# A change to a kernel

A Trainium2 kernel in Tile. Each change is traced through the code before it is run; then its result is given, and at the end why.

## The inputs

From the reference program:

~~~python
kernel_name = 'mk_pixart_resid_d2_seqx_r4_76b3ec'
~~~

The reference program's inputs, by name, type and shape:

~~~text
x: float32 [1, 2048, 256]
ctx_1024: float32 [1, 1601, 256]
condB_tau: float32 [1]
fside_BxS2_0: float32 [1, 1601]
condB_pt: float32 [1]
_lenS2: int32 [1]
L0_xcond_Wq: float32 [256, 256]
L0_xcond_bq: float32 [256]
L0_xcond_Wk: float32 [256, 256]
L0_xcond_bk: float32 [256]
L0_xcond_Wv: float32 [256, 256]
L0_xcond_bv: float32 [256]
L0_xcond_Wo: float32 [256, 256]
L0_xcond_bo: float32 [256]
L0_ffn_router_w: float32 [8, 256]
L0_ffn_router_b: float32 [8]
L0_ffn_expert_w: float32 [8, 256, 256]
L0_ffn_expert_b: float32 [8, 256]
L1_xcond_W_a: float32 [256, 256]
L1_xcond_W_c: float32 [256, 512]
L1_ffn_slot_init: float32 [64, 256]
L1_ffn_w1: float32 [512, 128]
L1_ffn_b1: float32 [128]
L1_ffn_w2: float32 [128, 64]
L1_ffn_b2: float32 [64]
L1_ffn_tau: float32 [1]
L1_ffn_Wih: float32 [768, 256]
L1_ffn_Whh: float32 [768, 256]
L1_ffn_bih: float32 [768]
L1_ffn_bhh: float32 [768]
L1_ffn_wq: float32 [256, 64]
L1_ffn_bq: float32 [64]
L1_ffn_wk: float32 [256, 64]
L1_ffn_bk: float32 [64]
L1_ffn_wv: float32 [256, 256]
L1_ffn_bv: float32 [256]
L1_ffn_ln_g: float32 [256]
L1_ffn_ln_b: float32 [256]
L1_ffn_wvp: float32 [256, 256]
L1_ffn_bvp: float32 [256]
L1_ffn_wo: float32 [256, 256]
L1_ffn_bo: float32 [256]
~~~

## The kernel

This version passes the check below. Parts that the changes do not touch are left out, as marked.

~~~python
from contextlib import ExitStack
import numpy as np
import concourse.bass as bass
import concourse.tile as tile
from concourse import mybir
from concourse.masks import make_identity
from concourse._compat import with_exitstack
F32 = mybir.dt.float32
F32R = mybir.dt.float32r
BF16 = mybir.dt.bfloat16
I32 = mybir.dt.int32
AF = mybir.ActivationFunctionType
ALU = mybir.AluOpType
AX = mybir.AxisListType
PSUM = bass.MemoryType.PSUM
P = 128
T = 2048
D = 256
S = 1601
NT = T // P
LB = 512
NLB = T // LB
TPB = LB // P
NS = (S + P - 1) // P
H = 16
E = D // H
HP = 32
NG = 4
NE = 8
NSLOT = 64
NW = 64
NK = NW + 1
EPS = 1e-5
HR, W = 64, 3
ROW_OFF, ROW_SHIFT = W * E, W * E + 2
NROW = 3 * E + 4
VW = E + 1
SP = 1608
# ... lines 39 to 44 stand in the diff
def body(ctx: ExitStack, tc: tile.TileContext, a: dict, out: bass.AP):
    nc = tc.nc
    keep = ctx.enter_context(tc.tile_pool(name="keep", bufs=1))
    work = [ctx.enter_context(tc.tile_pool(name="work", bufs=1))]
    x_sb = keep.tile([P, NT, D], F32, name="x_sb")
    def load(pool, name, cols, engine=None, rows=P, **kw):
        src = a[name]
        n = src.shape[0] // rows
        t = pool.tile([rows, n, cols], F32, name=name + "_sb", **kw)
        (engine or nc.sync).dma_start(t, src.rearrange("(c p) n -> p c n", p=rows))
        return t
    def load_rows(pool, name, rows=P, engine=None):
        t = pool.tile([rows, a[name].shape[0]], F32, name=name + "_b")
        (engine or nc.gpsimd).dma_start(t, a[name].partition_broadcast(rows))
        return t
    ident = keep.tile([P, P], F32, name="ident")
    make_identity(nc, ident)
    mhalf = keep.tile([P, 4], F32, name="mhalf")
    nc.gpsimd.memset(mhalf, -0.5)
    def layer_norm_stats(src, n, rows=P):
        stats = work[0].tile([P, 4, 6], F32, name="ln_stats")
        mv = work[0].tile([P, 4, 2], F32, name="ln_mv")
        for i in range(n):
            nc.vector.bn_stats(stats[:rows, i, :], src[:, i, :])
        for i in range(n):
            nc.vector.bn_aggr(mv[:rows, i, :], stats[:rows, i, :])
        ve = work[0].tile([P, 4], F32, name="ln_ve")
        nc.vector.tensor_scalar_add(ve[:rows, :n], mv[:rows, :n, 1], EPS)
        rstd = work[0].tile([P, 4], F32, name="ln_rstd")
        nc.gpsimd.tensor_tensor(rstd[:rows, :n], ve[:rows, :n], mhalf[:rows, :n], ALU.pow)
        return mv, rstd
    def layer_norm_apply(src, dst, i, stats, rows=P):
        mv, rstd = stats
        nc.vector.tensor_scalar(
            dst[:, i, :], src[:, i, :], mv[:rows, i, 0:1], rstd[:rows, i : i + 1],
            ALU.subtract, ALU.mult,
        )
    def layer_norm(src, dst, n, rows=P):
        stats = layer_norm_stats(src, n, rows)
        for i in range(n):
            layer_norm_apply(src, dst, i, stats, rows)
    def transpose_block(xn, dst, ps_pool, tag):
        for c in range(2):
            ps = ps_pool.tile([P, LB], F32, tag=tag, name="tr_ps")
            for t in range(TPB):
                nc.tensor.transpose(
                    ps[:, t * P : (t + 1) * P], xn[:, t, c * P : (c + 1) * P], ident
                )
            if c == 0:
                nc.vector.tensor_copy(dst[:, c, :], ps)
            else:
                nc.scalar.copy(dst[:, c, :], ps)
    xnT = keep.tile([P, 2, LB], F32, name="xnT")
    ew = keep.tile([P, 2, NE * D], F32, name="expert_wT_sb")
    rw = keep.tile([P, 2, NE], F32, name="router_wT_sb")
    rb = keep.tile([P, NE], F32, name="router_b_b")
    eb = keep.tile([NE, D], F32, name="eb")
    rev = keep.tile([P, 1, NE], F32, name="rev")
    gate_0 = keep.tile([P, TPB, NE], F32, name="gate_0")
    def load_experts():
        nc.sync.dma_start(ew, a["expert_wT"].rearrange("(c p) n -> p c n", p=P))
        nc.sync.dma_start(rw, a["router_wT"].rearrange("(c p) n -> p c n", p=P))
        nc.sync.dma_start(rb, a["router_b"].partition_broadcast(P))
        nc.sync.dma_start(eb, a["expert_b"])
        rev_i = work[0].tile([P, 1, NE], I32, name="rev_i", bufs=1)
        nc.gpsimd.iota(rev_i, pattern=[[0, 1], [-1, NE]], base=NE, channel_multiplier=0)
        nc.vector.tensor_copy(rev, rev_i)
    def route(xT, ps, pool, gate):
        n = gate.shape[1]
        full = [P, n, NE]
        for t in range(n):
            for c in range(2):
                nc.tensor.matmul(
                    ps[:, t, :], xT[:, c, t * P : (t + 1) * P], rw[:, c, :],
                    start=c == 0, stop=c == 1,
                )
        lg = pool.tile([P, TPB, NE], F32, name="r_lg")[:, :n]
        nc.vector.tensor_tensor(lg, ps, rb.unsqueeze(1).to_broadcast(full), ALU.add)
        mx = pool.tile([P, TPB, 1], F32, name="r_mx")[:, :n]
        nc.vector.tensor_reduce(mx, lg, AX.X, ALU.max)
        d = pool.tile([P, TPB, NE], F32, name="r_d")[:, :n]
        nc.vector.tensor_tensor(d, lg, mx.to_broadcast(full), ALU.subtract)
        nc.scalar.activation(d, d, AF.Exp)
        yield
        w = pool.tile([P, TPB, 1], F32, name="r_w")[:, :n]
        nc.vector.tensor_reduce(w, d, AX.X, ALU.add)
        nc.vector.reciprocal(w, w)
        nc.vector.tensor_tensor(d, lg, mx.to_broadcast(full), ALU.is_equal)
        nc.vector.tensor_tensor(d, d, rev.to_broadcast(full), ALU.mult)
        at = pool.tile([P, TPB, 1], F32, name="r_at")[:, :n]
        nc.vector.tensor_reduce(at, d, AX.X, ALU.max)
        nc.vector.tensor_tensor(gate, d, at.to_broadcast(full), ALU.is_equal)
        nc.vector.tensor_tensor(gate, gate, w.to_broadcast(full), ALU.mult)
        yield
    with (
# ... lines 140 to 146 stand in the diff
        kt = [kt_all[:, g] for g in range(NG)]
        v = att.tile([P, NS, H * VW + HP - VW + 1], F32, name="v")
        nq = 3
        qt = [att.tile([P, 2, LB], F32R, name=f"qt{n}") for n in range(nq)]
        ql = [att.tile([P, 2, LB], F32R, name=f"ql{n}") for n in range(nq)]
        hi_lo = [att.tile([P, LB], F32R, name=f"q{w}") for w in ("hi", "lo")]
        kb_all = att.tile([P, NG, 2, SP], BF16, name="kb")
        kb = [kb_all[:, g] for g in range(NG)]
        qb = [att.tile([P, 2, LB], BF16, name=f"qb{n}") for n in range(2)]
        one_two = [att.tile([P, LB], BF16, name=f"qp{w}") for w in range(2)]
        xn = att.tile([P, TPB, D], F32, name="xn")
        def raw(t):
            return t.bitcast(F32) if t.dtype == F32R else t
        k_rows = [dram.tile([P * W, SP], BF16, name=f"k_rows{n}") for n in range(2)]
        q_rows = [
            [
                [dram.tile([P * W, LB], t, name=f"q_rows{b}{n}{t == BF16:d}") for n in range(2)]
                for b in range(2)
            ]
            for t in (F32, BF16)
        ]
        def store_rows(rows, at, t, span=slice(None)):
            dst = rows.rearrange("(p w) s -> p w s", w=W)[:, at, span]
            src = raw(t)[:, span].unsqueeze(1)
            nc.sync.dma_start(dst, src.to_broadcast([P, dst.shape[1], dst.shape[2]]))
        def head_rows(rows, g, h):
            n = 2 * E * W
            at = h * HR * W + (g % 2) * n
            return rows[at : at + n, :].rearrange("(l r) s -> r l s", l=2)
        def fetch_rows(dst, rows, g):
            for h in range(2):
# ... lines 178 to 210 stand in the diff
                nc.vector.tensor_reduce(
                    neg, self.mx.rearrange("p a t c h -> p a t h c"), AX.X, ALU.max,
                    negate=True,
                )
                view = neg.rearrange("p a t h -> p t a h")
                nc.vector.tensor_copy(nsp[:, :, :, :, 0].bitcast(F32R), view)
                nc.vector.tensor_tensor(
                    nsp[:, :, :, :, 1], view, nsp[:, :, :, :, 0], ALU.subtract
                )
            def turned(self):
                q = qt[self.u % nq]
                ps = small()
                nT = att.tile([8, LB], F32, name="nT")
                for t in range(TPB):
                    nc.tensor.transpose(
                        ps[:8, t * P : (t + 1) * P],
                        self.nsp[:, t].rearrange("p a h w -> p (a h w)"), ident,
                    )
                nc.scalar.copy(nT, ps[:8, :])
                for pl in range(2):
                    for h in range(2):
                        r = h * HR + ROW_SHIFT
                        nc.sync.dma_start(
                            raw(q[r : r + 2, pl, :]),
                            nT[(pl * 2 + h) * 2 : (pl * 2 + h) * 2 + 2, :],
                        )
        def first_part(hi, ps, bias):
            nc.scalar.activation(hi, ps, AF.Identity, bias=bias)
        def second_part(lo, hi, ps, bias):
            nc.vector.scalar_tensor_tensor(lo, ps, bias, raw(hi), ALU.add, ALU.subtract)
# ... lines 241 to 247 stand in the diff
            cols = att.tile([P, 7], F32, name="cols")
            d = proj.tile([P, DP], F32, name="d")
            def load_ctx(engine, half, c):
                s0, sn = half * 2 * CH, (2 * CH, S - 2 * CH)[half]
                engine.dma_start(ctxT[:, c, s0 : s0 + sn], ctxT_in[:, c, s0 : s0 + sn])
            def load_x(engine, lb):
                ts = slice(lb * TPB, (lb + 1) * TPB)
                engine.dma_start(x_sb[:, ts, :], x_in[:, ts, :])
            nc.scalar.dma_start(cols, a["cols"])
            wk = load(proj, "WkT_h", D)
            load_ctx(nc.scalar, 0, 1)
            load_ctx(nc.sync, 0, 0)
            load_x(nc.scalar, 0)
            nc.sync.dma_start(d, a["delta"])
            load_ctx(nc.sync, 1, 0)
            load_ctx(nc.scalar, 1, 1)
            wq = load(att, "WqT_h", D, nc.scalar)
            wv = load(proj, "WvT", D)
            bk, bq, bv = cols[:, 0:2], cols[:, 2:4], cols[:, 4:6]
            nc.gpsimd.memset(ctxT[:, :, S:], 0.0)
            nc.gpsimd.memset(qb[1], 1.0)
            for n in range(nq):
                nc.gpsimd.memset(raw(qt[n]), 1.0)
                nc.gpsimd.memset(raw(ql[n]), 0.0)
            tau4 = proj.tile([P, 1], F32, name="tau4")
            nc.vector.tensor_scalar_mul(tau4, cols[:, 6:7], 0.25)
            nc.vector.tensor_scalar_mul(bk, bk, tau4)
            nc.vector.tensor_scalar_mul(wk, wk, tau4)
            pick = x_sb[:, 3 * TPB : 3 * TPB + 2, :].rearrange("p t d -> p (t d)")
            pick = pick.bitcast(BF16).rearrange("p (k l r) -> p k l r", k=4, l=2)
            nc.vector.memset(pick, 0.0)
            picked = pick.rearrange("p k l (h r) -> p k l h r", h=2)
            from_ident = ident.rearrange("p (h r) -> p h r", h=2)
            for k, ws in enumerate(((0, 1), (2,), (0, 2), (1,))):
                for w in ws:
                    for pl in range(2):
                        nc.vector.tensor_copy(
                            picked[:, k, pl, :, w : W * E : W],
                            from_ident[:, :, pl * E : (pl + 1) * E],
                        )
            pick_off = proj.tile([2, P], BF16, name="pick_off")
            nc.vector.memset(pick_off, 0.0)
            at_off = slice(ROW_OFF, ROW_OFF + 2)
            nc.vector.tensor_copy(
                pick_off.rearrange("p (h r) -> p h r", h=2)[:, :, at_off],
                ident[:2, :2].unsqueeze(1).to_broadcast([2, 2, 2]),
            )
            units = x_sb[:, 3 * TPB + 2, :]
            less_f = proj.tile([P, P], F32R, name="less_f")
            less_b = units[:, 0 : P // 2].bitcast(BF16)
            more_b = units[:, P // 2 : P].bitcast(BF16)
            nc.vector.tensor_scalar_mul(less_f, ident, -1.0)
# ... lines 300 to 302 left out
            nc.vector.tensor_reduce(ones, from_ident[:, :, at_off], AX.XY, ALU.add)
# ... lines 304 to 318 left out
            def fetch_offsets(rows, dst, g0, g1):
                n = rows.shape[0]
                for h in range(2):
                    r = h * HR + ROW_OFF
                    nc.sync.dma_start(
                        raw(dst[r : r + n, g0:g1]).rearrange("r g l s -> r (g l) s"),
                        rows[:, :SP].unsqueeze(1).to_broadcast([n, 2 * (g1 - g0), SP]),
# ... lines 326 to 332 left out
            def keys(n, half, part, ps):
                s0 = (half * 2 + part) * CH
                for c in range(2):
                    nc.tensor.matmul(
                        ps[:, part, :CH], wk[:, c, n * P : (n + 1) * P],
                        ctxT[:, c, s0 : s0 + CH], start=c == 0, stop=c == 1,
                    )
            def pieces(t, half):
                return t[:, half * 2 * CH : (half + 1) * 2 * CH].rearrange(
                    "p (k s) -> p k s", k=2
                )
            def first_keys(n, half, ps, hi):
                first_part(pieces(hi, half), ps[:, :, :CH], bk[:, n : n + 1])
            def second_keys(n, half, ps, hi, lo):
                second_part(
                    pieces(lo, half), pieces(hi, half), ps[:, :, :CH], bk[:, n : n + 1]
                )
            def store_search_keys(n, span=slice(None)):
                store_rows(k_rows[n], slice(0, 2), k1, span)
                store_rows(k_rows[n], slice(2, 3), k2, span)
            def fetch_search_keys(g):
                fetch_rows(kb[g], k_rows[g // 2], g)
            def spread(g):
                hi, lo = khi_of[g // 2], klo_of[g // 2]
                for w, t in ((1, hi), (2, hi), (0, lo)):
                    for h in range(2):
                        for pl in range(2):
                            f = h * HR + (2 * (g % 2) + pl) * E
                            nc.sync.dma_start(
                                raw(kt[g][h * HR + w : h * HR + W * E : W, pl, :]),
# ... lines 363 to 376 left out
            def block(lb):
                xb = x_sb[:, lb * TPB : (lb + 1) * TPB, :]
                rstd_of = []
                def stats():
                    rstd_of.append(layer_norm_stats(xb, TPB))
# ... lines 382 to 387 left out
                for c in range(2):
                    def turned(c=c):
                        ps = small()
# ... lines 391 to 393 left out
                    yield turned
                for n in range(2):
                    def project(n=n):
                        ps = small()
# ... lines 398 to 414 left out
            def store_queries(lb, n):
                search, rows = q_rows[1][lb % 2][n], q_rows[0][lb % 2][n]
                store_rows(search, slice(0, W, 2), one_two[0])
                store_rows(search, slice(1, 2), one_two[1])
                store_rows(rows, slice(0, 2), hi_lo[0])
                store_rows(rows, slice(2, 3), hi_lo[1])
            def take(ps, weights, part, stop=True):
                nc.tensor.matmul(
                    ps, weights, part, start=False, stop=stop, skip_group_check=True
                )
            def all_parts(ps, b):
                for t in (one_two, hi_lo):
                    first_part(t[0], ps, b)
                take(ps, less_b, one_two[0])
                first_part(one_two[1], ps, b)
                take(ps, more_b, one_two[0], False)
                take(ps, less_f, hi_lo[0])
# ... lines 432 to 434 left out
            def single():
                turns.append(0)
                if len(turns) % 2:
                    return ps_x.tile([P, LB], F32, tag="px", name="x_ps")
                return small()
            def pick_piece(c, pl):
                ps = single()[:, :CH]
                s0 = c * CH
                for k, t in enumerate((k1, k2)):
                    nc.tensor.matmul(
                        ps, pick[:, k, pl, :], t[:, s0 : s0 + CH], start=k == 0, stop=False
                    )
                nc.tensor.matmul(ps, pick_off, off_r[:, s0 : s0 + CH], start=False, stop=True)
                nc.scalar.copy(kb[0][:, pl, s0 : s0 + CH], ps)
            def pick_keys(half, pl, scalar):
                ps = big()
                for part in range(2):
                    s0 = (half * 2 + part) * CH
                    for k, t in enumerate((k1, k2)):
                        nc.tensor.matmul(
                            ps[:, part, :CH], pick[:, k, pl, :], t[:, s0 : s0 + CH],
                            start=k == 0, stop=False,
                        )
                    nc.tensor.matmul(
                        ps[:, part, :CH], pick_off, off_r[:, s0 : s0 + CH],
                        start=False, stop=True,
                    )
                dst = pieces(kb[0][:, pl, :], half)
                if scalar:
                    nc.scalar.copy(dst, ps[:, :, :CH])
                else:
                    nc.vector.tensor_copy(dst, ps[:, :, :CH])
            kept_q = []
            def pick_queries(ps, b):
                first_part(one_two[0], ps, b)
                second_part(one_two[1], one_two[0], ps, b)
                kept_q.append((ps, b))
                pick_keys(1, 0, True)
                to = big()
                for pl in range(2):
                    for k in range(2):
                        nc.tensor.matmul(
                            to[:, pl, :], pick[:, 2 + k, pl, :], one_two[k],
                            start=k == 0, stop=k == 1,
                        )
                nc.scalar.activation(qb[0][:, 0, :], to[:, 0, :], AF.Identity, bias=ones)
                nc.vector.tensor_scalar_add(qb[0][:, 1, :], to[:, 1, :], ones)
# ... lines 482 to 484 left out
            def fill_search(u):
                lb, g = divmod(u, NG)
                fetch_rows(qb[u % 2], q_rows[1][lb % 2][g // 2], g)
            def fill(u):
                lb, g = divmod(u, NG)
                rows = q_rows[0][lb % 2][g // 2]
                fetch_rows(qt[u % nq], rows, g)
                for h in range(2):
                    src = head_rows(rows, g, h).rearrange("(e w) l s -> e w l s", w=W)
                    nc.sync.dma_start(
                        raw(ql[u % nq][h * HR : h * HR + W * E : W]), src[:, W - 1]
                    )
            first = list(block(0))
            spare = [ps_x.tile([P, LB], F32, tag="px", name="busy_ps")]
            on = [qb[1]]
            def busy(n):
                src = on[0][:, 0, :LB]
                for _ in range(n):
# ... lines 503 to 507 left out
            ps_of = [two() for _ in range(2)]
# ... lines 509 to 529 left out
            def rest_of_first():
                first_part(hi_lo[0], *kept_q[0])
                first_keys(0, 1, ps_of[1], khi)
                take(kept_q[0][0], less_f, hi_lo[0])
                first_part(hi_lo[1], *kept_q[0])
                store_queries(0, 0)
            def seconds_of_first():
                for part in range(2):
                    s0 = (2 + part) * CH
                    take(ps_of[1][:, part, :CH], less_f, khi[:, s0 : s0 + CH])
                first_keys(0, 1, ps_of[1], klo)
                spread(0)
            def fetch_first():
                fill(0)
                fetch_offsets(off_rows[0], kt_all, 0, 1)
                fetch_offsets(off_rows[1], kb_all, 1, NG)
                fill_search(1)
                fetch_search_keys(1)
                fill(1)
                spread(1)
                fetch_offsets(off_rows[0], kt_all, 1, NG)
            rest = [
                rest_of_first,
                seconds_of_first,
                *(lambda c=c: pick_piece(c, 1) for c in range(4)),
                fetch_first,
                first[6],
            ]
            kept_k = {}
            def other_keys(c):
                ps = kept_k[c] = single()[:, :CH]
                s0 = c * CH
                for k in range(2):
                    nc.tensor.matmul(
                        ps, wk[:, k, P : 2 * P], ctxT[:, k, s0 : s0 + CH],
                        start=k == 0, stop=k == 1,
                    )
                at, b = slice(s0, s0 + CH), bk[:, 1:2]
                for hi in (k1, khi_of[1]):
                    first_part(hi[:, at], ps, b)
            def other_parts(c):
                ps, b, at = kept_k[c], bk[:, 1:2], slice(c * CH, (c + 1) * CH)
                second_part(klo_of[1][:, at], khi_of[1][:, at], ps, b)
                take(ps, less_b, k1[:, at])
                first_part(k2[:, at], ps, b)
            for c in range(4):
                rest += [lambda c=c: other_keys(c), lambda c=c: other_parts(c)]
            def spread_others():
                fill_search(2)
                fill(2)
                for g in (2, 3):
                    spread(g)
                    fetch_search_keys(g)
# ... lines 583 to 599 stand in the diff
        with (
# ... lines 601 to 607 stand in the diff
            nc.sync.dma_start(bo, a["bo"].partition_broadcast(P))
            load_x(nc.sync, 1)
            spread_others()
            def bias():
                bvr = att2.tile([P, 2, P], F32, tag="osb", name="bvr")
                for c in range(2):
                    nc.vector.tensor_copy(bvr[:, c, :], bv[:, c : c + 1].to_broadcast([P, P]))
                ps = small()
                for c in range(2):
                    nc.tensor.matmul(
                        ps[:, :D], bvr[:, c, :], wo[:, c, :], start=c == 0, stop=c == 1
                    )
                nc.vector.tensor_tensor(bo, bo, ps[:, :D], ALU.add)
                residual(0)
# ... lines 622 to 650 stand in the diff
                lb, g = divmod(u, NG)
                osb = att2.tile([P, TPB, P], F32, name="osb")
                nc.scalar.copy(osb.rearrange("p t q -> p (t q)"), acc)
                if g == 0:
                    nat_of[lb] = att2.tile([P, TPB, D], F32, name="nat", bufs=1)
                nat = nat_of[lb]
                def rows():
                    ps = small()
                    for t in range(TPB):
                        turn(ps, osb, t, 0)
                    ps = ps.rearrange("p (t j r) -> p t j r", t=TPB, r=HP)
                    rec = att2.tile([P, TPB, NG, 1], F32, name="rec")
                    nc.vector.reciprocal(rec, ps[:, :, :, E : E + 1])
                    nc.vector.tensor_tensor(
                        nat[:, :, g * NG * E : (g + 1) * NG * E].rearrange(
                            "p t (j r) -> p t j r", r=E
                        ),
                        ps[:, :, :, 0:E], rec.to_broadcast([P, TPB, NG, E]), ALU.mult,
                    )
                yield rows
                if g < NG - 1:
                    return
                aT = att2.tile([P, 2, LB], F32, name="aT", bufs=1)
                for c in range(2):
                    def turned(c=c):
                        ps = small()
                        for t in range(TPB):
                            turn(ps, nat, t, c)
                        nc.scalar.copy(aT[:, c, :], ps)
                    yield turned
                for half in range(2):
                    def out_half(half=half):
                        ps = small().rearrange("p (t d) -> p t d", t=2)
                        for tt in range(2):
                            t = half * 2 + tt
                            for c in range(2):
                                nc.tensor.matmul(
                                    ps[:, tt, :], aT[:, c, t * P : (t + 1) * P], wo[:, c, :],
                                    start=c == 0, stop=c == 1,
                                )
                        xs = x_sb[:, lb * TPB + half * 2 : lb * TPB + half * 2 + 2, :]
                        nc.vector.tensor_tensor(xs, xs, ps, ALU.add)
                    yield out_half
            def block_0():
                steps = list(block(0))[:5]
                routed = []
                def begin():
                    ps = small()[:, : TPB * NE].rearrange("p (t e) -> p t e", e=NE)
                    routed.append(route(xnT, ps, att2, gate_0))
                    next(routed[0])
                return steps + [begin, lambda: next(routed[0])]
            def weigh(u, i, acc, es):
                n = srows(i)
                for j in range(NG):
                    h = (u % NG) * NG + j
                    nc.tensor.matmul(
                        acc[HP * j : HP * (j + 1), :], v[:n, i, h * VW : h * VW + HP],
                        es[j // 2][:n, j % 2, :], start=i == 0, stop=i == NS - 1,
                    )
                if i == NS - 1:
                    later.extend(finish(u, acc))
            blocks_at = {(0, 8): 1, (NG, 2): 2, (2 * NG, 2): 3}
            before = None
            for u in range(NU):
                acc = None
                for i in range(NS):
                    if (u, i) == (0, 4):
                        later.insert(0, bias)
                    if (u, i) == (0, 1):
                        for lb in range(2, NLB):
                            load_x(nc.sync, lb)
                    if (u, i) == (2, 0):
                        load_experts()
                    if (u, i) == (NU - 3, 2):
                        later.extend(block_0())
                    if (u, i) in blocks_at:
                        lb = blocks_at[u, i]
                        later.extend(block(lb))
                        later.append(lambda lb=lb: residual(lb))
                    if u and i == 6 and u + nq - 1 < NU:
                        assert u % NG != 2 or len(later) < 2, (u, len(later))
                        fill(u + nq - 1)
                        fill_search(u + nq - 1)
                    n = srows(i)
                    es = []
                    assert i or len(begun) >= u, (u, begun)
                    ready = bool(later)
                    for pl in range(2):
                        slot = (u * NS + i) * 2 + pl
                        look(slot)
                        ps = two()
                        for k, q in enumerate((qt, ql)):
                            for h in range(2):
                                rows = slice(h * HR, h * HR + NROW)
                                nc.tensor.matmul(
                                    ps[:n, h, :], kt[u % NG][rows, pl, i * P : i * P + n],
                                    q[u % nq][rows, pl, :], start=k == 0, stop=k == 1,
                                )
# ... lines 749 to 762 stand in the diff
                        acc = ps_o.tile([P, LB], F32, tag="po", name="acc")
                    before = (u, i, acc, es)
            weigh(*before)
            while later:
                later.pop(0)()
    late = ctx.enter_context(tc.tile_pool(name="late", bufs=1))
    moe = ctx.enter_context(tc.tile_pool(name="moe", bufs=2))
    work[0] = ctx.enter_context(tc.tile_pool(name="work4", bufs=8))
    slot = ctx.enter_context(tc.tile_pool(name="slot", bufs=1))
    y_pool = ctx.enter_context(tc.tile_pool(name="ps_y", bufs=4, space=PSUM))
    ps_pool = ctx.enter_context(tc.tile_pool(name="ps", bufs=3, space=PSUM))
    si_pool = ctx.enter_context(tc.tile_pool(name="ps_si", bufs=1, space=PSUM))
    ctx.enter_context(tc.manual_schedule())
    def bank(shape, name):
        n = int(np.prod(shape[1:]))
        ps = ps_pool.tile([P, LB], F32, tag="ps", name=name)[: shape[0], :n]
        if len(shape) == 3:
            ps = ps.rearrange("p (a b) -> p a b", a=shape[1])
        return ps
    ctx_sb = late.tile([P, NS, D], F32, name="ctx_sb")
    nfull = S // P
    nc.sync.dma_start(
        ctx_sb[:, :nfull, :], a["ctx"][: nfull * P, :].rearrange("(i p) d -> p i d", p=P)
    )
    nc.sync.dma_start(ctx_sb[: S - nfull * P, nfull, :], a["ctx"][nfull * P :, :])
    wa = load(late, "W_aT", D)
    wc = load(late, "W_cT", D)
    sT = load(late, "slotT", NSLOT)
    w1 = load(late, "w1", D // 2)
    w2 = load(late, "w2", NSLOT)
    whh = load(late, "WhhT", 3 * D)
    wih = load(late, "WihT", 3 * D)
    wsq = load(late, "wq", D // 4)
    wsk = load(late, "wk", D // 4)
    wsv = load(late, "wv", D)
    wvpT = load(late, "wvpT", D)
    wout = load(late, "wo", D)
    slen_i = late.tile([P, 1], I32, name="slen_i")
    nc.gpsimd.dma_start(slen_i, a["slen"].partition_broadcast(P))
    pt = load_rows(late, "pt")
    b1 = late.tile([P, 1], F32, name="b1")
    nc.gpsimd.dma_start(b1, a["b1"])
    b2 = load_rows(late, "b2")
    rtau = load_rows(late, "rtau")
    s_nat = late.tile([NSLOT, D], F32, name="s_nat")
    nc.gpsimd.dma_start(s_nat, a["slot"])
    bih = load_rows(late, "bih", NSLOT)
    bhh = load_rows(late, "bhh", NSLOT)
    bsq = late.tile([NSLOT, 1], F32, name="bsq")
    nc.gpsimd.dma_start(bsq, a["bsq"])
    bsk = late.tile([NSLOT, 1], F32, name="bsk")
# ... lines 814 to 818 left out
    BLOCKS = [(0, TPB), (TPB, TPB), (2 * TPB, TPB), (3 * TPB, 2), (3 * TPB + 2, 2)]
    calm = []
    def busy(n):
        for _ in range(n if calm else 0):
# ... lines 823 to 826 left out
    def of_block(lb):
        t0, nt = BLOCKS[lb]
        return x_sb[:, t0 : t0 + nt, :], nt
    def normed(lb, xn, xT):
        xb, nt = of_block(lb)
        stats = []
        for t in range(0, nt, 2):
            stats.append(layer_norm_stats(xb[:, t : t + 2], 2))
# ... lines 835 to 850 left out
    def turned_gate(lb):
        gate, nt = gate_of[lb], BLOCKS[lb][1]
        ps = bank([NE, nt * P], "g_ps")
        for t in range(nt):
            nc.tensor.transpose(ps[:, t * P : (t + 1) * P], gate[:, t, :], ident)
        gT = moe.tile([NE, LB], F32, name="gT")
        nc.scalar.copy(gT[:, : nt * P], ps)
        return gT
    def front(lb):
        xn = moe.tile([P, TPB, D], F32, name="xn2")
        xT = moe.tile([P, 2, LB], F32, name="xT2")
# ... lines 862 to 864 left out
        ps = bank([P, nt, NE], "r_ps")
        gate_of[lb] = moe.tile([P, TPB, NE], F32, name="r_gate")[:, :nt]
        yield from route(xT, ps, moe, gate_of[lb])
    def experts(lb):
# ... lines 869 to 871 left out
        for t in range(nt):
            tok = slice(t * P, (t + 1) * P)
# ... lines 874 to 890 left out
            if t % 2:
                ps = y_pool.tile([P, 2, D], F32, tag="y", name="eb_ps")
                for k in range(2):
                    tok = slice((t - 1 + k) * P, (t + k) * P)
# ... lines 895 to 898 left out
    def window():
        for _ in range(5):
# ... lines 901 to 909 left out
        nc.vector.tensor_scalar(base, base, float(S - NW), None, ALU.min)
# ... lines 911 to 916 left out
        at = late.tile([NW, 1], F32, name="at")
        nc.vector.tensor_copy(at, at_i)
        nc.vector.tensor_tensor(at, at, base[:NW, :], ALU.add)
        nc.vector.tensor_copy(at_i, at)
# ... lines 921 to 950 left out
        nc.vector.tensor_reduce(nout, inr, AX.X, ALU.add)
        nc.vector.tensor_scalar(nout, nout, -1.0, float(S - 1), ALU.mult, ALU.add)
        row_i = late.tile([P, NS], I32, name="row_i")
        nc.gpsimd.iota(row_i, pattern=[[P, NS]], base=0, channel_multiplier=1)
        row = late.tile([P, NS], F32, name="row")
# ... lines 956 to 961 left out
        one = late.tile([1, 1], F32, name="one")
        nc.gpsimd.memset(one, 1.0)
        for _ in range(4):
# ... lines 965 to 967 left out
        ps = bank([P, 2, NW], "eT_ps")
# ... lines 969 to 974 left out
        ps = bank([1, D], "out_ps")
# ... lines 976 to 983 left out
        ps = bank([P, 2], "oT_ps")
# ... lines 985 to 991 left out
        ps = bank([P, 2, NW], "m_ps")
# ... lines 993 to 998 left out
        nc.vector.tensor_tensor(
            m[:, :, :NW], ps, inr.unsqueeze(1).to_broadcast([P, 2, NW]), ALU.mult
        )
        yield
        ps = bank([NK, D], "ew_ps")
# ... lines 1004 to 1009 left out
    def windowed(lb):
# ... lines 1011 to 1013 left out
        xT = moe.tile([P, 2, LB], F32, name="xT3")
        yield from normed(lb, xn, xT)
        m, neg, nout, evw = ready["window"]
        ps = bank(full, "s3_ps")
# ... lines 1018 to 1025 left out
        mx = moe.tile([P, TPB, 1], F32, name="mx3")[:, :nt]
        nc.vector.tensor_reduce(mx, sc, AX.X, ALU.max)
        nc.vector.tensor_tensor(sc, sc, mx.to_broadcast(full), ALU.subtract)
# ... lines 1029 to 1031 left out
        nc.vector.tensor_reduce(sm, sc, AX.X, ALU.add)
# ... lines 1033 to 1037 left out
        ps = bank([NK, nt * P], "t3_ps")
        for t in range(nt):
            nc.tensor.transpose(ps[:, t * P : (t + 1) * P], sc[:, t, :], ident)
        scT = moe.tile([NK, LB], F32, name="scT")
        nc.scalar.copy(scT[:, : nt * P], ps)
        yield
        for half in range(nt // 2):
            ps = bank([P, 2, D], "o3_ps")
            for tt in range(2):
                tok = slice((half * 2 + tt) * P, (half * 2 + tt + 1) * P)
# ... lines 1048 to 1058 left out
    xn4 = slot.tile([P, NT, D + 1], F32, name="xn4")
    nc.gpsimd.memset(xn4[:, :, D : D + 1], 1.0)
    aT = slot.tile([P, T], F32R, name="aT4")
    psi = si_pool.tile([NSLOT, D + 1], F32, name="si_ps")
    hidden = {}
    def slots():
        smT = slot.tile([P, 2, 1], F32, name="smT")
        nc.vector.tensor_reduce(smT, sT, AX.X, ALU.add)
# ... lines 1067 to 1071 left out
        ps = bank([P, 1], "b1_ps")
# ... lines 1073 to 1076 left out
        brz = slot.tile([NSLOT, 2 * D], F32, name="brz")
        nc.vector.tensor_tensor(brz, bih[:, 0 : 2 * D], bhh[:, 0 : 2 * D], ALU.add)
        ps = bank([NSLOT, 2 * D], "rz_ps")
# ... lines 1080 to 1085 left out
        hn = slot.tile([NSLOT, D], F32, name="hn")
        ps = bank([NSLOT, D], "hn_ps")
# ... lines 1088 to 1094 left out
        ps = bank([P, 2, D], "w2_ps")
# ... lines 1096 to 1103 left out
        ps = bank([1, D], "b2_ps")
# ... lines 1105 to 1107 left out
        bboth = slot.tile([1, D], F32, name="bboth")
        nc.vector.tensor_copy(bboth, ps)
        ones = slot.tile([1, P], F32, name="ones4")
# ... lines 1111 to 1115 left out
    def weights(lb):
        t0, nt = BLOCKS[lb]
        full = [P, nt, NSLOT]
        xb = xn4[:, t0 : t0 + nt, 0:D]
        xT = moe.tile([P, 2, LB], F32, name="xT4")
        yield from normed(lb, xb, xT)
        xs = x_sb[:, t0 : t0 + nt, :]
        nc.gpsimd.tensor_tensor(
            xs, xs, bso.unsqueeze(1).to_broadcast([P, nt, D]), ALU.add
        )
        ps = bank([P, nt * P], "h_ps")
        for c in range(2):
            nc.tensor.matmul(ps, w1[:, c, :], xT[:, c, : nt * P], start=c == 0, stop=c == 1)
        hT = moe.tile([P, LB], F32, name="hT")
# ... lines 1130 to 1132 left out
        ps = bank(full, "l_ps")
# ... lines 1134 to 1138 left out
        nc.vector.tensor_tensor(lg, ps, b2.unsqueeze(1).to_broadcast(full), ALU.add)
# ... lines 1140 to 1142 left out
        rest = moe.tile([P, TPB, NSLOT], F32, name="rest")[:, :nt]
        for t in range(nt):
            nc.vector.max(mx8[:, t, :], lg[:, t, :])
            nc.vector.match_replace(rest[:, t, :], mx8[:, t, :], lg[:, t, :], -3e38)
        busy(4)
        yield
        nc.vector.tensor_tensor(rest, rest, lg, ALU.not_equal)
# ... lines 1150 to 1153 left out
        nc.vector.tensor_tensor(lg, lg, rest, ALU.mult)
        sm = moe.tile([P, TPB, 1], F32, name="sm4")[:, :nt]
        nc.vector.tensor_reduce(sm, lg, AX.X, ALU.add)
# ... lines 1157 to 1159 left out
        nc.vector.tensor_tensor(
            alpha, lg.unsqueeze(2).to_broadcast(two_of),
            sm.unsqueeze(2).to_broadcast(two_of), ALU.mult,
# ... lines 1163 to 1165 left out
        for t in range(nt):
            nc.tensor.matmul(
                psi, alpha[:, t, 0, :], xn4[:, t0 + t, :],
                start=t0 + t == 0, stop=t0 + t == NT - 1,
            )
        ps = bank([P, nt * P], "at_ps")
        for t in range(nt):
            nc.tensor.transpose(ps[:, t * P : (t + 1) * P], alpha[:, t].rearrange("p k s -> p (k s)"), ident)
        at = aT[:, t0 * P : (t0 + nt) * P]
        nc.scalar.copy(at, ps)
        yield
        nc.vector.tensor_tensor(
            at[NSLOT:], ps[NSLOT:], at[NSLOT:].bitcast(F32), ALU.subtract
# ... lines 1179 to 1181 left out
        rows = [r for r in rows if r is not None]
# ... lines 1183 to 1193 left out
    def aside(n):
        done = []
        while beside and len(done) < n:
            row = beside.pop(0)
            if next(row, beside) is not beside:
                done.append(row)
        beside.extend(done)
    for lb in range(NB):
        ahead = front(lb + 1) if lb + 1 < NB else iter(())
        beside.insert(0, ahead)
        for n, _ in enumerate(experts(lb)):
# ... lines 1205 to 1207 left out
        for _ in ahead:
            pass
        if lb == 0:
            beside.append(slots())
        beside.append(after(windowed(lb), weights(lb)))
    calm.append(y_pool.tile([P, 2, D], F32, tag="y", name="busy_ps"))
# ... lines 1214 to 1216 left out
    den = slot.tile([NSLOT, 1], F32, name="den")
    nc.vector.tensor_scalar_add(den, psi[:, D : D + 1], 1e-8)
    nc.vector.reciprocal(den, den)
    si = slot.tile([NSLOT, D], F32, tag="si", name="si")
    nc.vector.tensor_scalar_mul(si, psi[:, 0:D], den)
    def turned(src, name, times=1):
        ps = bank([P, 2, NSLOT], name + "_ps")
# ... lines 1224 to 1227 left out
        if times == 1:
            t = slot.tile([P, 2, NSLOT], F32, name=name)
            nc.vector.tensor_copy(t, ps)
        else:
            t = slot.tile([P, 2, times, NSLOT], F32, name=name)
            nc.vector.tensor_copy(
                t, ps.unsqueeze(2).to_broadcast([P, 2, times, NSLOT])
            )
        return t
    siT = turned(si, "siT")
# ... lines 1238 to 1240 left out
    for ps, span in ((psz, slice(0, 2 * D)), (psn, slice(2 * D, 3 * D))):
# ... lines 1242 to 1249 left out
    bn = slot.tile([NSLOT, D], F32, tag="si", name="bn")
# ... lines 1251 to 1254 left out
    sn = slot.tile([NSLOT, D], F32, name="sn")
# ... lines 1256 to 1258 left out
    snT = turned(sn, "snT")
    qk = []
    for wt, b, name in ((wsq, bsq, "q4"), (wsk, bsk, "k4")):
        ps = bank([NSLOT, NSLOT], name + "_ps")
        for c in range(2):
            nc.tensor.matmul(ps, wt[:, c, :], snT[:, c, :], start=c == 0, stop=c == 1)
        t = slot.tile([NSLOT, NSLOT], F32, name=name)
        nc.vector.tensor_scalar_add(t, ps, b)
        qk.append(t)
# ... lines 1268 to 1270 left out
    v4 = slot.tile([NSLOT, D], F32, name="v4")
    nc.vector.tensor_tensor(v4, psv, bsv, ALU.add)
    ps = bank([NSLOT, NSLOT], "qk_ps")
    nc.tensor.matmul(ps, qk[0], qk[1], start=True, stop=True)
    busy(5)
    nmx = slot.tile([NSLOT, 1], F32, name="nmx4")
    nc.vector.tensor_reduce(nmx, ps, AX.X, ALU.max, negate=True)
    scale = float((D // 4) ** -0.5)
    nc.vector.tensor_scalar_mul(nmx, nmx, scale)
    pa = slot.tile([NSLOT, NSLOT], F32, name="pa4")
    ssum = slot.tile([NSLOT, 1], F32, name="ssum")
    nc.scalar.activation(pa, ps, AF.Exp, bias=nmx, scale=scale, accum_out=ssum)
    nc.vector.reciprocal(ssum, ssum)
    nc.vector.tensor_scalar_mul(pa, pa, ssum)
    ps = bank([NSLOT, NSLOT], "pt_ps")
    nc.tensor.transpose(ps, pa, ident[:NSLOT, :NSLOT])
    paT = slot.tile([NSLOT, NSLOT], F32, name="paT")
    nc.vector.tensor_copy(paT, ps)
    ps = bank([NSLOT, D], "sc_ps")
    nc.tensor.matmul(ps, paT, v4, start=True, stop=True)
    busy(9)
    y = slot.tile([NSLOT, 1, D], F32, name="y4")
    nc.vector.tensor_tensor(y[:, 0, :], sn, ps, ALU.add)
    layer_norm(y, y, 1, rows=NSLOT)
    both, bboth, ones = hidden["both"]
    yT = turned(y[:, 0, :], "yT", 2)
    ps = bank([P, D], "s2_ps")
    nc.tensor.matmul(ps, ones, bboth, start=True, stop=False)
# ... lines 1299 to 1303 left out
    parts = [slot.tile([P, D], F32R, name=f"s2_{k}") for k in range(2)]
# ... lines 1305 to 1307 left out
    for t2 in range(NT // 2):
        ps = bank([P, 2, D], "f_ps")
# ... lines 1310 to 1316 left out
        o = moe.tile([P, 2, D], F32, name="o", bufs=3)
        tl = slice(t2 * 2, t2 * 2 + 2)
        nc.vector.tensor_tensor(o, x_sb[:, tl, :], ps, ALU.add)
        nc.sync.dma_start(o_out[:, tl, :], o)
def lay_out(i):
# ... lines 1322 to 1326 left out
    delta[:S] = i["fside_BxS2_0"][0]
# ... lines 1328 to 1333 left out
    got = {
# ... lines 1335 to 1352 left out
        "slot": i[f + "slot_init"],
# ... lines 1354 to 1390 left out
~~~

## The check

Each version is built for the chip and then run in the instruction-level simulator with its race detector on. The run must end, and the outputs must be finite and agree with the reference within bounds. A version can fail by a data race, a semaphore race, a deadlock, NaN or inf, wrong values, a read of memory that it has not written, or a refusal by the build. The simulator fills memory that was never written with NaN and refuses most reads of bytes that still belong to an earlier tile. Tile gives a tile its slot at its first write; tiles of one tag take their slots in the order in which the code first writes them, while other ready work may be reordered; a deadlock over slots is found when the kernel is built.

## Change 1, to the kernel above

~~~diff
--- before.py
+++ after.py
@@ -39,6 +39,10 @@
 CH = SP // 4
 DP = 13
 PADDED = -3e38
+NFULL = TPB * 2 * (S // LB)
+NBP = NFULL + 2
+NB_UNIT = 2 * NBP
+REST = S - S // LB * LB
 def srows(i):
     return min(P, S - i * P)
 @with_exitstack
@@ -140,7 +144,6 @@
         tc.tile_pool(name="att", bufs=1) as att,
         tc.tile_pool(name="dram", bufs=1, space=bass.MemoryType.DRAM) as dram,
         tc.tile_pool(name="ps_s", bufs=2, space=PSUM) as ps_s,
-        tc.tile_pool(name="ps_a", bufs=1, space=PSUM) as ps_a,
         tc.manual_schedule(),
     ):
         kt_all = att.tile([P, NG, 2, SP], F32R, name="kt")
@@ -178,33 +181,53 @@
                 nc.sync.dma_start(
                     raw(dst[h * HR : h * HR + W * E]), head_rows(rows, g, h)
                 )
+        pools = []
         def two():
             return ps_s.tile([P, 2, LB], F32, tag="psc", name="s_ps")
         def small():
-            return ps_a.tile([P, LB], F32, tag="pa1", name="a1_ps")
+            return pools[-1].tile([P, LB], F32, tag="pa1", name="a1_ps")
         def big():
-            return ps_a.tile([P, 2, LB], F32, tag="pa2", name="a2_ps")
+            return pools[-1].tile([P, 2, LB], F32, tag="pa2", name="a2_ps")
         def turn(ps, src, t, c, n=P):
             nc.tensor.transpose(ps[:, t * P : (t + 1) * P], src[:, t, c * P : c * P + n], ident)
         class Search:
             def __init__(self, u):
                 self.u, self.n = u, 0
                 self.mx = att.tile([P, 2, TPB, 4, 2], F32, name="mx", bufs=2)
+            def product(self, ps, pl, t, h, s0, n):
+                u, g = self.u, self.u % NG
+                rows = slice(h * HR, h * HR + ROW_SHIFT)
+                nc.tensor.matmul(
+                    ps, qb[u % 2][rows, pl, t * P : (t + 1) * P],
+                    kb[g][rows, pl, s0 : s0 + n], start=True, stop=True,
+                )
             def take(self, ps, m):
-                u, g = self.u, self.u % NG
-                n, self.n = self.n, min(self.n + m, 64)
-                for k in range(self.n - n):
-                    h, c = (n + k) % 2, (n + k) // 2 % 4
-                    t, pl = (n + k) // 8 % 4, (n + k) // 32
-                    rows = slice(h * HR, h * HR + ROW_SHIFT)
-                    nc.tensor.matmul(
-                        ps[:, k, :CH], qb[u % 2][rows, pl, t * P : (t + 1) * P],
-                        kb[g][rows, pl, c * CH : (c + 1) * CH], start=True, stop=True,
+                pl, i = divmod(self.n, NBP)
+                m = min(m, (NBP if i >= NFULL else NFULL) - i)
+                self.n += m
+                mx = self.mx[:, pl]
+                if i >= NFULL:
+                    h0 = i - NFULL
+                    of = ps[:, :m, : TPB * REST].rearrange("p m (t s) -> p m t s", t=TPB)
+                    for t in range(TPB):
+                        for k in range(m):
+                            self.product(of[:, k, t], pl, t, h0 + k, 3 * LB, REST)
+                    out = mx[:, :, 3, h0 : h0 + m].rearrange("p t h -> p h t")
+                    nc.vector.tensor_reduce(
+                        out if m > 1 else out[:, 0], of if m > 1 else of[:, 0], AX.X, ALU.max
                     )
-                flat = self.mx.rearrange("p a t c h -> p (a t c h)")
+                    return m
+                at = []
+                for k in range(m):
+                    t, c, h = (i + k) // 6, (i + k) // 2 % 3, (i + k) % 2
+                    at.append((t * 4 + c) * 2 + h)
+                    self.product(ps[:, k], pl, t, h, c * LB, LB)
+                flat = mx.rearrange("p t c h -> p (t c h)")
+                step = at[-1] - at[0] if m > 1 else 1
                 nc.vector.tensor_reduce(
-                    flat[:, n : self.n], ps[:, : self.n - n, :CH], AX.X, ALU.max
-                )
+                    flat[:, at[0] : at[-1] + 1 : step], ps[:, :m], AX.X, ALU.max
+                )
+                return m
             def least(self):
                 neg = att.tile([P, 2, TPB, 2], F32, name="neg", bufs=2)
                 nsp = self.nsp = att.tile([P, TPB, 2, 2, 2], F32, name="nsp", bufs=2)
@@ -241,7 +264,9 @@
         with (
             tc.tile_pool(name="proj", bufs=1) as proj,
             tc.tile_pool(name="ps_x", bufs=1, space=PSUM) as ps_x,
+            tc.tile_pool(name="ps_a", bufs=1, space=PSUM) as ps_a,
         ):
+            pools.append(ps_a)
             ctxT = proj.tile([P, 2, SP], F32, name="ctxT")
             ctxT_in = a["ctxT"].rearrange("(c p) s -> p c s", p=P)
             x_in = a["x"].rearrange("(t p) d -> p t d", p=P)
@@ -583,17 +608,18 @@
             rest.append(lambda: store_search_keys(1))
             rest += [lambda i=i: values(i) for i in range(NS)]
             search = Search(0)
-            for n in range(34):
-                if n < 32:
+            for n in range(28):
+                if n < 26:
                     search.take(two() if n % 2 else big(), 2)
                 else:
-                    (search.least, search.turned)[n - 32]()
-                if rest:
-                    rest.pop(0)()
-                if n % 2 and (2 < n < 18 or n == 31):
+                    (search.least, search.turned)[n - 26]()
+                for _ in range(2 if n % 4 == 3 and n > 10 else 1):
+                    if rest:
+                        rest.pop(0)()
+                if n % 2 and (2 < n < 18 or n == 25):
                     spare[0], on[0] = two()[:, 0, :], kb[0]
                     busy(5)
-                if n > 30:
+                if n > 24:
                     busy(4)
             for step in rest:
                 step()
@@ -601,7 +627,9 @@
             tc.tile_pool(name="att2", bufs=2) as att2,
             tc.tile_pool(name="esp", bufs=5) as esp,
             tc.tile_pool(name="ps_o", bufs=1, space=PSUM) as ps_o,
+            tc.tile_pool(name="ps_b", bufs=3, space=PSUM) as ps_b,
         ):
+            pools.append(ps_b)
             nat_of = {}
             wo = load(att2, "WoT", D, bufs=1)
             bo = att2.tile([P, D], F32, name="bo", bufs=1)
@@ -622,29 +650,27 @@
             NU = NLB * NG
             LEAD, NSL, LATE = 8, 2 * NS, 9
             searches, held, begun = [], [], []
-            taken, last, at, busy_to = 0, 1, 0, 0
-            def look(x):
-                nonlocal taken, last, at, busy_to
+            taken, at = 0, 0
+            def look(x, n=1):
+                nonlocal taken, at
                 at += 1
-                if held and held[0][0] + 3 < at and at >= busy_to:
+                if held and held[0][0] + 3 < at:
                     search = held.pop(0)[1]
                     search.turned()
                     begun.append(search.u)
-                    busy_to = at + 2
                     return
-                if taken >= min(64 * (NU - 1), 64 * (x + LEAD) / NSL):
-                    return
-                if not searches:
-                    searches.append(Search(taken // 64 + 1))
-                search = searches[0]
-                last = 2 if last == 1 or at < busy_to else 1
-                before = search.n
-                search.take(big() if last == 2 else small().unsqueeze(1), last)
-                taken += search.n - before
-                if search.n == 64:
-                    search.least()
-                    searches.pop()
-                    held.append((at, search))
+                for _ in range(n):
+                    if taken >= min(NB_UNIT * (NU - 1), NB_UNIT * (x + LEAD) / NSL):
+                        return
+                    if not searches:
+                        searches.append(Search(taken // NB_UNIT + 1))
+                    search = searches[0]
+                    taken += search.take(small().unsqueeze(1), 1)
+                    if search.n == NB_UNIT:
+                        search.least()
+                        searches.pop()
+                        held.append((at, search))
+                        return
             later, free = [], 0
             nat_of = {}
             def finish(u, acc):
@@ -749,14 +775,13 @@
                         e = esp.tile([P, 2, LB], F32, name="es")
                         nc.scalar.activation(e[:n], ps[:n], AF.Exp)
                         es.append(e)
-                    look(slot + 0.5)
+                    look(slot + 0.5, 2)
                     if before is not None:
                         weigh(*before)
                         look(slot)
                     if ready and slot >= free:
                         rest_of_it = later.pop(0)()
                         free = slot + (2 if len(later) > LATE or rest_of_it else 4)
-                        busy_to = at + (9 if rest_of_it else 2)
                         if rest_of_it:
                             later.insert(0, rest_of_it)
                     if i == 0:
~~~

### Trace

1. The hunks in order:
 - Constants: NFULL = 4·2·3 = 24, NBP = 26, NB_UNIT = 52, REST = 1601−1536 = 65.
 - `ps_a` leaves the outer `with`.
 - `small`/`big` take `pools[-1]`. `Search.take` now works in blocks of 512 columns plus a 65-column remainder and returns its count.
 - `ps_a` opens in the first inner `with`.
 - The first search loop goes from 34 to 28 trips, with extra pops from `rest`.
 - `ps_b` (bufs=3, PSUM) opens in the second inner `with`.
 - `look` uses only `small()`, may take twice, and loses `last` and `busy_to`.
 - The call becomes `look(slot + 0.5, 2)`, and the later `busy_to` write goes.

2. PSUM banks. Phase one: `ps_s` 2 bufs × 2 banks = 4, `ps_x` 1, `ps_a` pa1 1 + pa2 2 = 3, total 8. Phase two: `ps_s` 4, `ps_o` 1, `ps_b` 3 × 1, total 8. The Trainium skill's PSUM page gives 8 banks of 2 KiB, so both phases fit exactly. A `big()` call in phase two would add 3 × 2 = 6 banks. The printed callers are `pick_keys`, `pick_queries` and the first search loop, all in phase one, and `look` no longer calls it. Some block lines are left out and are not judged.

3. Are `small`/`big` ever called with `pools` empty? `first = list(block(0))` only collects closures, and `pools.append(ps_a)` stands first in that `with`. Phase two appends `ps_b` before `bias` or any block step runs, and closures read `pools[-1]` when called. Closed.

4. Block indices. For i=0: t=0, c=0, h=0, at=0, columns 0:512. For i=13: t=2, c=6%3=0, h=1, at=(8+0)·2+1=17. For i=23: t=3, c=11%3=2, h=1, at=(12+2)·2+1=29. These cover all (t, c<3, h). Output is 512 fp32 = one bank, the matmul limit. With m=2 every i is even, so the pair is h=0,1 of one (t,c), `step`=1, and `flat[:, a:a+2:1]` is [P,2] against [P,2,512]. With m=1 the step is 1 and the shape [P,1].

5. Remainder. At i=24, m=2: `of` is [P,2,4,65], and 4·65=260 ≤ 512 keeps each k in its own bank. `product` reads `kb` columns 1536:1601, inside SP=1608. Output slices start at multiples of 260 bytes, 4-byte aligned. `out` is [P,2,4], matching the reduce. With m=1: h0=0 then 1, `out[:, 0]` is [P,4], and `of[:, 0]` is [P,4,65]. At i=25, `NBP - i` = 1. Entries c=3 for all t and h are filled, so `least` reads 64 written values per partition and no NaN.

6. Four `start=True` matmuls share one bank in the remainder. Does one destroy another? `first_mm` clears bits, not data, by the Trainium skill's PSUM page; each product is a whole group of one matmul and nothing accumulates later. The columns are disjoint. The values survive until the reduce.

7. Does dropping columns 1601..1607 alter the maximum? They lie past S, and the score matmuls use `n = srows(i)`, which ends at 1601. The new search takes the maximum over exactly the keys scored, so the bound stays valid.

8. First loop. 13 takes of 2 per plane: takes 0..12 are plane 0, 13..25 plane 1, and n=26 is `least`, n=27 `turned`. Plane 1 of `kb[0]` comes from `pick_piece(c, 1)`, rest items 2..5, popped at n=2..5, before n=13. Plane 0 was read from n=0 in all four quarters by the old order too; part of its writing is left out, but the new first takes reach no column earlier than that: take 0 reads 0:512, where old takes 0 and 1 read 0:804.

9. Pops. `rest` holds 8 + 8 + 1 + 13 = 30 items, if the printed appends are all. Extra pops fall at n=11, 15, 19, 23, 27. Through n=24: 25+4=29; n=25 pops the last. The `spare` tile set at n=25 is then used by `busy` at n=25..27 with no further two() taken. At n=11 items 11 (`other_parts(1)`) and 12 (`other_keys(2)`) run, in list order, so each `kept_k` is consumed before the next key step; item 15 comes at n=14 and `store_search_keys(1)` at n=15, after k1/k2 are complete.

10. Rate in phase two. The looks per i are one for each pl, then `look(slot + 0.5, 2)`, then `look(slot)`: 4 calls, 5 takes; the first i has 3 calls, 4 takes. Unit 0: through i=9, takes = 4+45 = 49 and `at` = 39. At i=10: 50, 51, then 52 at `at`=42, so `held` gets (42, search). `turned` needs 45 < at, that is at=46, the third look of i=11. `begun` is [1] before u=1, i=0, so the assert holds.

11. A middle unit: 65 takes are possible, 52 needed, and `turned` costs at most 2. Unit 0 ends with 64−2=62 taken; reaching 104 needs 42, about 9 trips, so search 2 ends near i=8 or 9 and is turned about one trip later. Later units start nearer the budget and finish by i=9. The last: the cap 52·15 = 780 stops takes after search 15, and `return` leaves harmlessly.

12. Can search u+2 read `qb[u%2]` before `fill_search(u + 2)` at i==6? Its first take needs 52(u+1) < 2(x+8), so x > 26u+18, i.e. i=9 of unit u; the fill is at i=6 (slot 12). Search u, the old reader of that buffer, ended in unit u−1. For u=0, `fill_search(2)` is in `spread_others`. `turned` for u+1 writes `qt[(u+1)%3]`, filled one unit before. Closed.

13. Deadlock over pa1? Old code steered searches to `big()` while a step returned `rest_of_it` and presumably kept its `small()` tile; `project`'s lines are left out. Now looks draw from the same tag meanwhile. Suppose A is kept and B, C, D are taken, 5 per trip. Strict rotation would give D the slot of A, whose last reader stands later in the PE/Vector order: a cycle. The slot is however given at first write from a pool of free slots, and B's only reader, its `tensor_reduce`, precedes D. So D takes B's slot. One kept tile, plus one live look or `turned` tile, is 2 of 3. Only one remainder exists at a time, since it is inserted at the head of `later`.

14. Other small() users: `bias`, `rows`, `turned`, `out_half` use theirs within the step. `route` reads its `ps` into `lg` before its first yield. The pacing of `later` depends on `slot` and `free`, which are unchanged, so the `len(later) < 2` assert sees the same lengths.

15. Weighing: indices, shapes, bank total and pacing all close. The riskiest new access is the look tile in pa1 while a projection keeps its own; it is closed by `bufs=3` with slots drawn from the free ones. A smaller doubt is a left-out use of `big()` or `ps_a` in phase two. The forecast is that the version passes.

Verdict before the run: it passes the check (chance of passing: 86 in 100).

### Result

The version passed the check. It also gave the right result on a Trainium2 chip.

## Why change 1 passed

A near version failed with a data race:

~~~text
PsumBankConflict: PSUM bank conflict (core 0): PE WRITE(a2_ps_476) and the earlier PE WRITE(a2_ps_476) both use PSUM bank 6, partitions 0-31, and nothing orders them: the earlier instruction is PE instruction #240 and engine PE is only synchronized with PE instructions through #224. PSUM collision: two Tensor Engine matmuls from different row tiles (stationary operands at SBUF partitions 0 and 64, tiling mode 64x128) write the same PSUM bank quadrant (partitions 0-127 and 0-127) without ordering. The PE array runs different row tiles of one tiling mode concurrently; on trn2 this is NRT error 1004 (PSUM_COLLISION) at 4 or more fp32 columns per matmul and silently wrong sums at 1-2 columns.
[cut]
~~~

From that version to this one:

~~~diff
--- before.py
+++ after.py
@@ -208,14 +208,12 @@
                 mx = self.mx[:, pl]
                 if i >= NFULL:
-                    of = ps[:, :m, : 4 * REST].rearrange("p m (t h s) -> p m t h s", t=2, h=2)
-                    t0 = (i - NFULL) * 2
-                    for k in range(m):
-                        for t in range(2):
-                            for h in range(2):
-                                self.product(of[:, k, t, h], pl, t0 + 2 * k + t, h, 3 * LB, REST)
-                    out = mx[:, t0 : t0 + 2 * m, 3, :]
+                    h0 = i - NFULL
+                    of = ps[:, :m, : TPB * REST].rearrange("p m (t s) -> p m t s", t=TPB)
+                    for t in range(TPB):
+                        for k in range(m):
+                            self.product(of[:, k, t], pl, t, h0 + k, 3 * LB, REST)
+                    out = mx[:, :, 3, h0 : h0 + m].rearrange("p t h -> p h t")
                     nc.vector.tensor_reduce(
-                        out, ps[:, :m, : 4 * REST].rearrange("p m (x s) -> p m x s", s=REST)
-                        if m > 1 else of[:, 0], AX.X, ALU.max,
+                        out if m > 1 else out[:, 0], of if m > 1 else of[:, 0], AX.X, ALU.max
                     )
                     return m
~~~

`Search.product` takes its stationary operand from rows starting at `h * HR`, so partition 0 or 64. The two heads are therefore different row tiles. The Trainium skill's PSUM page says different row tiles must not write one bank at the same time, and that software must order them.

The easiest place to break this is the 65-column remainder, where one bank now holds four products. Here `self.product(of[:, k, t], pl, t, h0 + k, 3 * LB, REST)` ties the head to k. Since k selects the bank, each bank receives four t products of a single row tile. The full blocks also keep the heads apart: `i` is even when m = 2, so h = 0 and 1 go to `ps[:, 0]` and `ps[:, 1]`.

The near version looped over `h` inside `of[:, k, t, h]`, so both heads wrote the same bank. Its message names `a2_ps_476`, bank 6, and stationary partitions 0 and 64. The tile name fits the first remainder: takes 0 to 11 use up the 24 full blocks, and n = 12 calls `big()`. The pair is likely two neighbouring products with h = 0 and h = 1; only #240, the earlier one, is named. Disjoint 65-column ranges gave no protection, because the rule is per bank and quadrant.

The trace in hindsight. The forecast was right, but the decisive risk was never tested. Step 6 asked about four matmuls in one bank and closed on has_written bits and "The columns are disjoint", which would equally have cleared the near version.

False in step 8: "the new first takes reach no column earlier than that". New take 0 reads 0:512, old take 0 read 0:402; new take 2 ends at 1536, old take 2 at 1206. False in step 11: "Unit 0 ends with 64−2=62 taken". The two-take look that brings the count to 52 returns at once and loses its second take, so unit 0 ends with 61 and reaching 104 needs 43. The conclusion about the pace stands.

False in step 15: "The riskiest new access is the look tile in pa1"; it is the shared remainder bank.

Step 13 rested on left-out `project` lines and a presumed kept tile, step 8 partly on left-out writes to `kb[0]`. The pass settles that no slot deadlock is found and that these earlier reads are ordered.

To carry over. When a change packs several matmuls into one PSUM bank, list the start partition of each stationary operand per bank. Disjoint columns do not make different row tiles safe.
